# A change to a kernel

A Trainium2 kernel in raw Bass. Each change is traced through the code before it is run; then its result is given, and at the end why.

## The inputs

From the reference program:

~~~python
kernel_name = 'mk_decoder_preln_d1_seqx_r4_af5c03'
~~~

The reference program's inputs, by name, type and shape:

~~~text
x: float32 [8, 256, 512]
ctx_2048: float32 [8, 256, 512]
L0_attn_Wq: float32 [512, 512]
L0_attn_Wkv: float32 [512, 512]
L0_attn_Wo: float32 [512, 512]
L0_attn_bo: float32 [512]
L0_xattn_ssm_kernel: float32 [32, 512]
L0_xattn_D: float32 [32]
L0_ffn_gate_w: float32 [64, 512]
L0_ffn_e_bias: float32 [64]
L0_ffn_w1: float32 [64, 256, 512]
L0_ffn_w2: float32 [64, 512, 256]
L0_ffn_shared_up_w: float32 [1024, 512]
L0_ffn_shared_down_w: float32 [512, 1024]
~~~

## The kernel

This version passes the check below. Parts that the changes do not touch are left out, as marked.

~~~python
import numpy as np
from contextlib import ExitStack
import concourse.bass as bass
from concourse import mybir
P = 128
B, S, D = 8, 256, 512
T = B * S
NT = T // P
DC = D // P
H, KVH, HD = 16, 8, 32
NEG = -1e9
WIN, GLOB = 128, 64
# ... lines 13 to 17 left out
E, K, NG, TKG, CAP, I = 64, 6, 8, 4, 128, 256
SHD = 1024
ROWS = T + P
XW = D + E
EPS = 1e-5
ODD, EVEN = list(range(1, NT, 2)), list(range(0, NT, 2))
# ... lines 24 to 26 left out
class Fills:
    def __init__(self, before, names, times=1):
        self.before, self.at, per = list(before), {}, [0] * NBANK
        for name, bank in names:
# ... lines 31 to 34 left out
        self.after = [a + times * b for a, b in zip(before, per)]
    def bank(self, name):
        return self.at[name][0]
    def free(self, name, i=0):
        bank, n = self.at[name]
        return (self.before[bank] + n + 1) + i * self.per[bank]
    def drained(self, name, i=0):
        return self.free(name, i) + 1
    def all_drained(self, bank):
        return self.after[bank] + 1
    def filled(self, name, i=0):
        bank, n = self.at[name]
        return (self.before[bank] + n + 1) + i * self.per[bank]
def program(nc, a, out):
# ... lines 49 to 53 left out
    xrows = nc.dram_tensor("token_rows", (ROWS, XW), f32, kind="Internal").ap()
    ctx = ExitStack()
    with ctx:
# ... lines 57 to 61 left out
        QT2 = sb("features_T", [P, DC, T])
        x3T = QT2
# ... lines 64 to 82 left out
        arena = sb("arena", [P, AREA])
# ... lines 84 to 141 left out
        suT = carve([DC, SHD])
        sdT = carve([SHD // P, D])
# ... lines 144 to 147 left out
        W = carve([NT, E], at=9216)
# ... lines 149 to 159 left out
        key = carve([T // 2], at=13312)
# ... lines 161 to 164 left out
        rev = carve([T // 2], at=4096)
        slotno = carve([P], rows=E)
        hid = carve([SHD // P, D], at=0)
        hlate = carve([SHD // P // 2, D], at=6144)
        late = x3T.rearrange("p c (g b h t) -> p c g b h t", g=2, b=4, h=2)
        UE, NY = 8, 4
        GROUP = 2 * UE
        TILE_LINKS = {2: "first", 11: "late", GROUP - 1: "second"}
        xg = carve([UE, XW], at=8192)
# ... lines 174 to 178 left out
        htile = carve([SHD // P, 2 * P], at=0)
# ... lines 180 to 185 left out
        full = [sem(f"bank{k}_filled") for k in range(NBANK)]
        empt = [sem(f"bank{k}_drained") for k in range(NBANK)]
# ... lines 188 to 231 left out
        gates_ready = sem("gates_ready")
        gates_written = sem("gates_written")
# ... lines 234 to 293 left out
                rot(("first", 3), ("end", "mid"), ("end", 1))
        for part in ("xT", "qk", "kqT"):
            prepared_fills(part)
        FA0 = Fills([0] * NBANK, names)
        FA = []
        for i in range(PAIRS):
            names = []
            pair_fills(i)
            FA.append(Fills(FA[-1].after if FA else FA0.after, names))
        FA1 = FA[-1]
        FQ = Fills(FA1.after, [(("x2T", t), 4 + t % 4) for t in range(NT)])
        names = [(("o", t), 4 + k % 4) for k, t in enumerate(ODD)]
        names += [(("x3T", t), 4 + k % 4) for k, t in enumerate(ODD)]
        names += [(("logit", 0), 3), (("logit", 1), 3), (("logit", 2), 2)]
        names += [(("selT", q), 4 + q) for q in range(2)]
        FC = Fills(FQ.after, names)
        names = []
        for c in range(2):
            names += [(("up", c, j), j % 4) for j in range(SHD // P)]
        names += [(("dn", j), 4 + j) for j in range(4)]
        names += [(("idxT",), 0)]
        FS = Fills(FC.after, names)
        FE = Fills(FS.after, [(("xgT", s), s % 2) for s in range(UE)] + [(("h", s), 2 + s % 2) for s in range(UE)]
                   + [(("tile_up", k), 6) for k in range(2)] + [(("late",), 6)] + [(("tile_dn",), 7)],
                   E // UE)
        HEAD_LOOPS = SH // NTR - 4
        ASIDE = {19: ("o", 0), 20: ("o", 1), 21: ("o", 2), 22: ("o", 3),
                 28: ("x", 0), 29: ("x", 1), 30: ("x", 2), 31: ("x", 3)}
        aside_turn = {h: k for k, h in enumerate(sorted(ASIDE))}
        def aside_banks(h):
            return 4 * (h % 2) + 2, 4 * (h % 2) + 3
        def by_logit_part(v, part):
            g, first, end = ((0, 0, NT // 2), (1, 0, NX), (1, NX, NT // 2))[part]
            return v.rearrange("p (k g) e -> p g k e", g=2)[:, g, first:end, :]
        def late_rounds(end):
            return (4, 8) if end else (4, 14)
        block = ctx.enter_context(nc.Block())
        @block.sync
        def _(sp):
            for u in range(4):
                sp.dma_start(X[:, home(u), :], a["x"][u * P:(u + 1) * P, :]).then_inc(tile_loaded[u], 16)
            def load(dst, name, s):
                sp.dma_start(dst, a[name]).then_inc(s, 16)
            sp.wait_ge(tile_loaded[1], 16)
            load(wq, "wq", w_loaded)
            load(wkv, "wkv", w_loaded)
            load(rope, "rope", tables_loaded)
            load(bias, "bias", tables_loaded)
            load(bo, "bo", tables_loaded)
            load(wo, "wo", tables_loaded)
            load(kpad[:, P:], "kern", small_loaded)
            load(dcol[:], "skip", small_loaded)
            for s in (*empt, *conv_used, *conv_filled, *y_filled, *y_ready, hsq_ready):
                sp.sem_inc(s, 1)
            sp.sem_inc(scatter_landed, 5)
            sp.sem_inc(conv_done, 2)
            sp.wait_ge(tables_loaded, 16 * 4)
            for i in range(1, PAIRS):
                if i > 1:
                    sp.wait_ge(x_loaded, i * 32 - 32)
                for g in range(2):
                    sp.dma_start(by_parity[:, g, 2 * i:2 * i + 2, :],
                                 rows_by_parity(a["x"])[:, g, 2 * i:2 * i + 2, :]).then_inc(x_loaded, 16)
            sp.wait_ge(consts_ready, 1)
            sp.dma_start(out[T:ROWS, :], zeros[:]).then_inc(zero_written, 16)
            sp.dma_start(xrows[T:ROWS, 0:D], zeros[:]).then_inc(zero_written, 16)
            sp.dma_start(xrows[T:ROWS, D:XW], zeros[:, 0:E]).then_inc(zero_written, 16)
            sp.wait_ge(pad_ready, 1)
            sp.dma_start(toep[:], kpad[:]).then_inc(toep_written, 16)
            sp.wait_ge(full[FA1.bank(("vmid",))], FA1.filled(("vmid",)))
            sp.wait_ge(toep_written, 16)
            toep_v = bass.AP(toep.tensor, 1, [[P + D, SH], [1, P], [1, D]])
            with sp.Fori(0, SH // NTR) as i:
                for s in range(NTR):
                    sp.wait_ge(conv_filled[s], i + 1)
                    sp.wait_ge(toep_written, 16)
                    sp.dma_start(tring[:, s:s + 1, :], toep_v[ds(i * NTR + s, 1), :, :].rearrange("h p d -> p h d"))\
                      .then_inc(head_loaded[s], 16)
                    sp.dma_start(cring[:, s, :, :].rearrange("p m i -> p (m i)"),
                                 a["ctxE"][ds((i * NTR + s) * P, P), :]).then_inc(head_loaded[s], 16)
# ... lines 374 to 381 stand in the diff
                sp.wait_ge(x3_written[k], 16 * (NT // 2 // NX))
            for s in range(UE):
# ... lines 384 to 389 stand in the diff
                        sp.dma_start(rows_by_parity(out[0:T, :])[:, 0, first:last + 1, :],
                                     X[:, first:last + 1, :]).then_inc(out_written, 16)
                if s >= AHEAD:
                    sp.wait_ge(scatter_begun, s - AHEAD + 1)
                load_expert(s, 0)
            with sp.Fori(1, E // UE) as i:
                for s in range(UE):
                    sp.wait_ge(scatter_begun, i * UE + (s - AHEAD + 1))
                    load_expert(s, i)
            sp.wait_ge(added, 16 * (E + len(TILE_LINKS)))
        @block.gpsimd
        def _(pool):
            G.memset(ident[:], 0.0)
            G.memset(minus_half[:], -0.5)
            G.memset(minus_one[:], -1.0)
            G.memset(zeros[:], 0.0)
            G.memset(kpad[:, 0:P], 0.0)
            G.drain()
            G.affine_select(out=ident[:], in_=ident[:], compare_op=ALU.not_equal, fill=1.0, base=0,
                            pattern=[[-1, P]], channel_multiplier=1).then_inc(consts_ready, 1)
            def ln1_rstd(i):
                for k, u in enumerate((slice(0, 2), slice(2, 4)) if i == 0 else (slice(0, 4),)):
                    pool.wait_ge(stats_ready, i + 1 + (k if i == 0 else 1))
                    G.tensor_tensor(rstd1[:, u], rstd1[:, u], minus_half[:, u], ALU.pow).then_inc(rstd_ready, 1)
            def add_bias(i):
                pool.wait_ge(xln_ready, i * 4 + 4)
                xt = by_parity[:, :, 2 * i:2 * i + 2, :]
                G.tensor_tensor(xt, xt, bo.unsqueeze(1).unsqueeze(1).broadcast_to((P, 2, 2, D)), ALU.add)\
                 .then_inc(bo_added, 1)
            def rotate(F, n):
                for m in range(3):
                    for f in "kq":
                        pool.wait_ge(empt[F.bank((f, m))], F.drained((f, m), n))
                    G.tensor_tensor(roped[:, m, :], by_cos[:, m, :], by_sin[:, m, :], ALU.add).then_inc(rope_ready, 1)
            def softmax(b, c, i):
                pool.wait_ge(inverse_ready, i * 4 + (2 * b + c + 1))
                for q in range(QB):
                    e = prob[:, b, 4 * c:4 * c + 4, q, :]
                    G.tensor_tensor(e, e, rinv[:, b, 4 * c:4 * c + 4, q:q + 1].broadcast_to((P, 4, P)), ALU.mult)\
                     .then_inc(prob_ready, 1)
            def attention(F, n, i, more):
                softmax(0, 0, i)
                if more:
                    ln1_rstd(i + 1)
                softmax(0, 1, i)
                softmax(1, 0, i)
                softmax(1, 1, i)
                if more:
                    rotate(F, n)
                    add_bias(i + 1)
            ln1_rstd(0)
            rotate(FA0, 0)
            pool.wait_ge(tables_loaded, 16 * 4)
            add_bias(0)
            pool.wait_ge(consts_ready, 1)
            one_hot = [ident[:, 32 * k:32 * k + B].unsqueeze(2).broadcast_to((P, B, 64)) for k in range(4)]
            G.tensor_tensor(pick, one_hot[0], one_hot[1], ALU.add)
            for k in (2, 3):
                G.drain()
                G.tensor_tensor(pick, pick, one_hot[k], ALU.add)
            pool.wait_ge(small_loaded, 32)
            G.tensor_tensor(kpad[:, P:P + 1], kpad[:, P:P + 1], dcol[:], ALU.add).then_inc(pad_ready, 1)
            for i in range(PAIRS):
                attention(FA[i], 0, i, i < PAIRS - 1)
            def pair_products(s, i):
                pool.wait_ge(head_loaded[s], i * 32 + 32)
                pool.wait_ge(conv_filled[s], i + 1)
                c = cring[:, s, :, 0:SD]
                two = c.rearrange("p m (u k) -> p m u k", k=2)
                rows = kvb[:, s, :, :].rearrange("p m (u n) -> p m u n", u=4)
                M = DC * B
                G.tensor_tensor(rows[:, :, :, 5:9], c[:, :, 0:4].unsqueeze(3).broadcast_to((P, M, 4, 4)),
                                c[:, :, 4:8].unsqueeze(2).broadcast_to((P, M, 4, 4)), ALU.mult)
                G.tensor_tensor(rows[:, :, :, 0:2], two[:, :, :, 0:1].broadcast_to((P, M, 4, 2)), two, ALU.mult)
                G.tensor_tensor(rows[:, :, :, 2], two[:, :, :, 1], two[:, :, :, 1], ALU.mult)
                for h in range(2):
                    ins = G.tensor_tensor(rows[:, :, 2 * h:2 * h + 2, 3:5],
                                          c[:, :, 4 * h:4 * h + 2].unsqueeze(3).broadcast_to((P, M, 2, 2)),
                                          c[:, :, 4 * h + 2:4 * h + 4].unsqueeze(2).broadcast_to((P, M, 2, 2)),
                                          ALU.mult)
                ins.then_inc(kv_ready, 1)
            def half_sums(s, i):
                pool.wait_ge(conv_used[s], i + 2)
                pv = prodb[:, s % 2, 2 * B:, :, :].rearrange("p m j k -> p (m j) k")
                G.tensor_tensor(halfsum[:, s % 2].rearrange("p m j k -> p (m j) k"), pv[:, :, 0:4], pv[:, :, 4:8],
                                ALU.add).then_inc(half_ready, 1)
            pair_products(0, 0)
            pair_products(1, 0)
            for k, tiles in enumerate((slice(0, NT - 4), slice(NT - 4, NT))):
                pool.wait_ge(stats2_ready, k + 1)
                G.tensor_tensor(rstd[:, tiles], rstd[:, tiles], minus_half[:, tiles], ALU.pow).then_inc(rstd2_ready, 1)
            def add_even(h):
                pool.wait_ge(aside_drained, aside_turn[h] + 1)
                for k in range(2):
                    at = home(2 * (2 * ASIDE[h][1] + k))
                    ins = G.tensor_tensor(X[:, at, :], X[:, at, :], oeven[:, k, :], ALU.add)
                ins.then_inc(even_added, 1)
            def rstd3(parity, n, first=0, end=NT // 2):
                pool.wait_ge(stats3_ready, n)
                r = rstd[:].rearrange("p (k g) -> p g k", g=2)[:, parity, first:end]
                G.tensor_tensor(r, r, minus_half[:, first:end], ALU.pow).then_inc(rstd3_ready, 1)
            with pool.Fori(0, HEAD_LOOPS) as i:
                for s in range(NTR):
                    pair_products((s + 2) % NTR, i + (s + 2) // NTR)
                    half_sums(s, i)
            for h in range(HEAD_LOOPS * NTR, SH):
                if h + 2 < SH:
                    pair_products((h + 2) % NTR, (h + 2) // NTR)
                half_sums(h % NTR, h // NTR)
                if ASIDE.get(h + 1, " ")[0] == "o":
                    add_even(h + 1)
                if h == 24:
                    rstd3(0, 1)
            rstd3(1, 2, 0, NX)
            rstd3(1, 3, NX, NT // 2)
            G.drain()
            for h in range(2):
                G.iota(rev[h * E:(h + 1) * E, :], [[-1, T // 2]], base=T - h * (T // 2), channel_multiplier=0,
                       allow_small_or_imprecise_dtypes=True)
            G.iota(slotno, [[1, P]], base=0, channel_multiplier=0, allow_small_or_imprecise_dtypes=True)
            G.drain()
            for k in range(4):
                G.iota(tile_rows[32 * k:32 * k + 32, 0:2], [[T // 8, 2]], base=32 + 64 * k, channel_multiplier=1,
                       allow_small_or_imprecise_dtypes=True)
            for k in range(4):
                G.iota(tile_rows[32 * k:32 * k + 32, 2:3], [[0, 1]], base=T // 8 + 64 * k, channel_multiplier=1,
                       allow_small_or_imprecise_dtypes=True)
            G.drain().then_inc(rev_ready, 1)
            def square(dst, src):
                G.tensor_tensor(dst, src, src, ALU.mult).then_inc(hid_ready, 1)
# ... lines 520 to 532 stand in the diff
            G.drain()
            width = E // 2
            G.tensor_tensor(t2[:, :, 0:width], W[:, :, 0:width], W[:, :, width:2 * width], ALU.add)
            G.drain()
            while width > 1:
                width //= 2
                G.tensor_tensor(t2[:, :, 0:width], t2[:, :, 0:width], t2[:, :, width:2 * width], ALU.add)
                G.drain()
            G.tensor_scalar(cnt, t2[:, :, 0], 1e-20, None, ALU.add)
            G.drain()
            G.tensor_tensor(cnt, cnt, minus_one[:], ALU.pow)
            G.drain()
# ... lines 545 to 550 stand in the diff
            pool.wait_ge(gates_written, 16)
            pool.wait_ge(zero_written, 16 * 3)
            pool.wait_ge(idx_ready, 1)
            def gather(s):
                pool.indirect_dma_start(xg[:, s, :], None, xrows, bass.IndirectOffsetOnAxis(ap=idxg[:, s:s + 1], axis=0))\
                    .then_inc(xg_loaded[s], 16)
            def scatter(s, i, before):
                pool.wait_ge(y_ready[s % NY], i * (UE // NY) + (s // NY + 2))
                if before is not None:
                    pool.wait_ge(added, before)
                    pool.sem_inc(scatter_landed, 1)
                pool.indirect_dma_start(out, bass.IndirectOffsetOnAxis(ap=idxs[:, s % NY:s % NY + 1], axis=0),
                                        ysb[:, s % NY, :], None, compute_op=ALU.add).then_inc(added, 16)
                if before is not None:
                    pool.wait_ge(scatter_begun, i * UE + s)
                G.tensor_tensor(begun_mark[:], minus_half[:, 0:1], minus_half[:, 0:1], ALU.mult).then_inc(scatter_begun, 1)
            def scatter_tiles(which, before):
                if which == "late":
                    g, rows = 2, late_out
                    pool.wait_ge(late_ready, E // UE)
                else:
                    g = ("first", "second").index(which)
                    rows = tiles_out[:, g, :, :]
                    pool.wait_ge(tile_ready, 4 * g + 4)
                pool.wait_ge(added, before)
                pool.sem_inc(scatter_landed, 1)
                pool.indirect_dma_start(out.rearrange("(r t) d -> r (t d)", t=4),
                                        bass.IndirectOffsetOnAxis(ap=idxt[:, g:g + 1], axis=0),
                                        rows.rearrange("p t d -> p (t d)"), None, compute_op=ALU.add)\
                    .then_inc(added, 16)
            last = E // GROUP - 1
            for s in range(UE):
                gather(s)
            pool.wait_ge(upper_written, 16 * 2)
            pool.wait_ge(out_written, 16 * 2)
            scatter(0, 0, None)
            def group(j, more):
                tiles = 0
                for r in range(GROUP):
                    n = r + 1
                    if not more and n in TILE_LINKS:
                        scatter_tiles(TILE_LINKS[n], j * (16 * GROUP) + 16 * (n + tiles))
                        tiles += 1
                    if n < GROUP:
                        scatter(n % UE, j * 2 + n // UE, j * (16 * GROUP) + 16 * (n + tiles))
                    elif more:
                        scatter(0, j * 2 + 2, j * (16 * GROUP) + 16 * GROUP)
                    if more or r < UE:
                        gather(r % UE)
            with pool.Fori(0, last) as j:
                group(j, True)
            group(last, False)
        @block.scalar
        def _(act):
            def load(dst, name, s):
                act.dma_start(dst, a[name]).then_inc(s, 16)
            def evacuate(fills, name, i, dst, src, scale=None):
                bank = fills.bank(name)
                act.wait_ge(full[bank], fills.filled(name, i))
                kw = {} if scale is None else {"scale": scale}
                A.activation(dst, src, ACT.Copy, **kw).then_inc(empt[bank], 1)
            def quad(bank, rows=P):
                return ps[0:rows, bank, :].rearrange("p (c t) -> p c t", c=4)
            def exps(b, c, i):
                for k in range(4 * c, 4 * c + 4):
                    act.wait_ge(max_ready, i * 16 + (8 * b + k + 1))
                    for q in range(QB):
                        ins = A.activation(prob[:, b, k, q, :], prob[:, b, k, q, :], ACT.Exp,
                                           bias=negmax[:, b, k, q:q + 1], scale=1.0,
                                           accum_out=rowsum[:, b, k, q:q + 1])
                    ins.then_inc(exp_ready, 1)
            def probs_T(F, n, b, c):
                for q in (0, 2):
                    name = ("pT", b, c, q)
                    evacuate(F, name, n, pT[:, 4 * c:4 * c + 4, q, :], quad(F.bank(name)))
            def by_token(o):
                return o.rearrange("p r (q t) -> p r q t", t=64)
            def by_block(bank):
                return ps[:, bank, 0:QB * P].rearrange("p (q r t) -> p r q t", q=QB, r=2)
            def attended(F, n, b):
# ... lines 631 to 635 left out
            def tokens_T(F, n):
                for u in range(4):
                    name = ("xT", u)
                    src = quad(F.bank(name))
                    if u == 2:
                        act.wait_ge(full[F.bank(name)], F.filled(name, n))
# ... lines 642 to 645 left out
            def middle_v(F, n):
                bank = F.bank(("vmid",))
                act.wait_ge(full[bank], F.filled(("vmid",), n))
# ... lines 649 to 652 left out
            def qk_T(F, n):
                bank = F.bank(("kT", 0))
                act.wait_ge(full[bank], F.filled(("kT", 0), n))
# ... lines 656 to 691 left out
            act.wait_ge(empt[FQ.bank(name)], FQ.drained(name))
# ... lines 693 to 703 left out
            def evacuate_even(h):
# ... lines 705 to 708 left out
                for k, bank in enumerate(aside_banks(h)):
# ... lines 710 to 712 left out
                    else:
                        ins = A.activation(x3T[:, :, t * P:(t + 1) * P], quad(bank), ACT.Copy)
                ins.then_inc(aside_drained, 1)
            def store_even(n):
                act.wait_ge(x3e_ready, n + 1)
                for k in range(2):
                    t = 2 * (2 * n + k)
                    act.dma_start(xrows[t * P:(t + 1) * P, 0:D], x3e[:, k, :]).then_inc(x3e_written, 16)
# ... lines 721 to 730 left out
            def hidden_out(c, j):
                bank = FS.bank(("up", c, j))
                act.wait_ge(full[bank], FS.filled(("up", c, j)))
                if c == 0:
                    dst, src = hid[:, j, :], ps[:, bank, :]
                else:
                    src = ps[:, bank, :].rearrange("p (m b) -> p b m", b=4)
                    dst = late[:, j, 0, :, 0, :] if j < 4 else hlate[:, j - 4, :].rearrange("p (b m) -> p b m", b=4)
                A.activation(dst, src, ACT.Relu).then_inc(empt[bank], 1)
            def logits_out(part):
                bank = FC.bank(("logit", part))
                act.wait_ge(full[bank], FC.filled(("logit", part)))
# ... lines 743 to 746 left out
            act.wait_ge(full[FC.bank(("o", ODD[-1]))], FC.filled(("o", ODD[-1])))
            logits_out(0)
            hidden_out(0, 0)
            for k, t in enumerate(ODD):
                name = ("x3T", t)
                evacuate(FC, name, 0, x3T[:, :, t * P:(t + 1) * P], quad(FC.bank(name)))
# ... lines 753 to 756 left out
            act.dma_start(rows_by_parity(out[0:T, :])[:, 1, :, :], by_parity[:, 1, :, :]).then_inc(upper_written, 16)
            act.wait_ge(even_added, NT // 4)
            act.dma_start(rows_by_parity(out[0:T, :])[:, 0, 4:8, :], X[:, 4:8, :]).then_inc(upper_written, 16)
            for c in range(2):
                for j in range(2 if c == 0 else 0, SHD // P):
                    hidden_out(c, j)
            with act.Fori(0, E // GROUP) as j:
                for r in range(GROUP):
                    s, i = r % UE, j * 2 + r // UE
                    evacuate(FE, ("xgT", s), i, xgT[:, s % 2, :, :], quad(FE.bank(("xgT", s))))
                    if r in (3, 5, 7, 9):
# ... lines 768 to 770 left out
                        act.wait_ge(full[6], FE.filled(("tile_up", q % 2), j * 2 + q // 2))
# ... lines 772 to 774 left out
                    act.wait_ge(full[bank], FE.filled(("h", s), i))
# ... lines 776 to 779 left out
        def _(dve):
            def heads(v):
                return v.rearrange("p (h d) -> p h d", d=HD)
            def scores_out(F, n, b, c):
                for g in range(4 + 1):
                    if g < 4:
                        bank = F.bank(("s", b, c, g))
                        dve.wait_ge(full[bank], F.filled(("s", b, c, g), n))
# ... lines 788 to 792 left out
                    if g:
                        dve.wait_ge(empt[F.bank(("s", b, c, g - 1))], F.drained(("s", b, c, g - 1), n))
                        V.tensor_reduce(negmax[:, b, 4 * c + g - 1, :], prob[:, b, 4 * c + g - 1, :, :],
                                        axis=AX.X, op=ALU.max, negate=True).then_inc(max_ready, 1)
            def probs_T(F, n, b, c):
                name = ("pT", b, c, 1)
                bank = F.bank(name)
                dve.wait_ge(full[bank], F.filled(name, n))
# ... lines 801 to 805 left out
            def attended(F, n, b, c=1):
                name = ("pv", b, c)
                bank = F.bank(name)
                dve.wait_ge(full[bank], F.filled(name, n))
# ... lines 810 to 812 left out
            def token_sums(F, n, i):
                for u in range(4):
                    dve.wait_ge(empt[F.bank(("xT", u))], F.drained(("xT", u), n))
# ... lines 816 to 820 left out
            def value_means(F, n):
                bank = F.bank(("vmean",))
                dve.wait_ge(full[bank], F.filled(("vmean",), n))
                V.tensor_scalar(vmean, ps[:, bank, 0:2 * B].rearrange("p (c b) -> p c b", c=2).unsqueeze(2)
                                .broadcast_to((P, 2, 4, B)), 1.0 / S, None, ALU.mult).then_inc(empt[bank], 1)
            def first_rows(F, n, j):
                bank = F.bank(("first", j))
                dve.wait_ge(bo_added, j + 1)
                dve.wait_ge(full[bank], F.filled(("first", j), n))
# ... lines 830 to 833 left out
            def first_stats(F, n, j):
                bank = F.bank(("first", j))
                dve.wait_ge(empt[bank], F.drained(("first", j), n))
                G, middle = (FA[j + 1], ("wo", "mid")) if j < PAIRS - 1 else (F, ("end", "mid"))
                dve.wait_ge(empt[G.bank(middle)], G.drained(middle))
                for b in range(2):
                    V.bn_stats(stats[:, 4 * j + 2 * b, :], X[:, home(4 * j + 2 * b), :])
            def project(F, key, part, i):
# ... lines 842 to 844 left out
                dve.wait_ge(full[bank], F.filled((key, part)))
# ... lines 846 to 853 left out
            def ln2_stats(F, key, part, i):
                bank = F.bank((key, part))
                dve.wait_ge(empt[bank], F.drained((key, part)))
# ... lines 857 to 891 left out
            def upper_v(F, n):
                bank = F.bank(("vhi",))
                dve.wait_ge(full[bank], F.filled(("vhi",), n))
# ... lines 895 to 898 left out
            def rotate(F, n, m):
# ... lines 900 to 903 left out
                dve.wait_ge(full[bank], F.filled(("q", m), n))
# ... lines 905 to 913 left out
                dve.wait_ge(full[bank], F.filled(("k", m), n))
# ... lines 915 to 919 left out
            def upper_keys(F, n):
                for b in range(2):
                    name = ("kT", 1 + b)
                    bank = F.bank(name)
                    dve.wait_ge(full[bank], F.filled(name, n))
# ... lines 925 to 1009 left out
            def features_T(t):
                bank = FQ.bank(("x2T", t))
                dve.wait_ge(full[bank], FQ.filled(("x2T", t)))
                V.tensor_copy(QT2[:, :, t * P:(t + 1) * P], ps[:, bank, :].rearrange("p (c t) -> p c t", c=4))\
                 .then_inc(empt[bank], 1)
            for t in range(2, NT):
                if t == NT - 4:
                    dve.wait_ge(rstd2_ready, 2)
                if t >= 4:
                    dve.wait_ge(full[FQ.bank(("x2T", t - 4))], FQ.filled(("x2T", t - 4)))
# ... lines 1020 to 1051 left out
            def ln3_variances(parity, first=0, end=NT // 2):
                V.drain()
                for t in (EVEN, ODD)[parity][first:end]:
# ... lines 1055 to 1091 left out
            def odd_sums(first, end):
                for k in range(first, end + 1):
                    if k < end:
                        t = ODD[k]
                        bank = FC.bank(("o", t))
                        dve.wait_ge(full[bank], FC.filled(("o", t)))
                        V.tensor_tensor(X[:, home(t), :], X[:, home(t), :], ps[:, bank, :], ALU.add).then_inc(empt[bank], 1)
                    if k > first:
                        before = ODD[k - 1]
                        dve.wait_ge(empt[FC.bank(("o", before))], FC.drained(("o", before)))
                        ln3_stats(before)
                ln3_variances(1, first, end)
            def odd_ln3(first, end):
                dve.wait_ge(rstd3_ready, 2 if first == 0 else 3)
                for k in range(first, end):
                    if k >= NX:
                        before = ("x3T", ODD[k - NX])
                        dve.wait_ge(full[FC.bank(before)], FC.filled(before))
                        dve.wait_ge(x3_written[k % NX], 16 * (k // NX))
                    ln3(x3[:, k % NX, :], ODD[k]).then_inc(x3_ready[k % NX], 1)
# ... lines 1112 to 1119 left out
            V.memset(W, 1.0)
            V.drain()
            V.memset(W[:, :, 0:1], 0.0)
            for k in range(3):
                part = by_logit_part(t1, k)
                dve.wait_ge(empt[FC.bank(("logit", k))], FC.drained(("logit", k)))
# ... lines 1126 to 1187 left out
            V.tensor_tensor_scan(t2.rearrange("p t e -> p (t e)"), W.rearrange("p t e -> p (t e)"), flat5, 0.0,
# ... lines 1189 to 1202 left out
            for q in range(2):
                bank = FC.bank(("selT", q))
                dve.wait_ge(full[bank], FC.filled(("selT", q)))
# ... lines 1206 to 1208 left out
            def best_keys(dst, src, rounds):
                for r in rounds:
                    left = src[:, 8 * r:T // 2]
# ... lines 1212 to 1216 left out
            def shared_out(j):
                bank = FS.bank(("dn", j))
                dve.wait_ge(full[bank], FS.filled(("dn", j)))
# ... lines 1220 to 1234 left out
            V.tensor_scalar(idxf, kvals, -1.0, float(T), ALU.mult, ALU.add)
# ... lines 1236 to 1240 left out
            bank = FS.bank(("idxT",))
            dve.wait_ge(full[bank], FS.filled(("idxT",)))
# ... lines 1243 to 1248 left out
            def hidden_squared(s, i):
                bank = FE.bank(("h", s))
                dve.wait_ge(empt[bank], FE.drained(("h", s), i))
# ... lines 1252 to 1262 left out
            def experts(j, count, end=False):
                for r in range(1, count + 1):
                    if r < GROUP - 1 or not end:
                        hidden_squared((r + 1) % UE, j * 2 + (r + 1) // UE)
                    if r in (11, 14):
                        b = (r - 11) // 3
                        dve.wait_ge(full[7], FE.filled(("tile_dn",), j * 2 + b))
# ... lines 1270 to 1274 left out
                    if r - 1 in late_rounds(end):
                        half = late_rounds(end).index(r - 1)
                        dve.wait_ge(full[6], FE.filled(("late",), j * 2 + half))
# ... lines 1278 to 1281 left out
                    if r in (2, 4, 6, 8):
                        q = r // 2 - 1
                        dve.wait_ge(empt[6], FE.drained(("tile_up", q % 2), j * 2 + q // 2))
# ... lines 1285 to 1293 left out
        def _(pe):
# ... lines 1295 to 1298 left out
            def wait_drained(F, n, names, then):
# ... lines 1300 to 1304 left out
                for bank, name in latest.items():
                    if bank != F.bank(then):
                        pe.wait_ge(empt[bank], F.drained(name, n))
# ... lines 1308 to 1368 left out
            def project(F, key, part, i):
                for b in range(2):
                    if b == part or part == "mid":
                        for c in range(2):
                            name = ("pv", b, c)
                            pe.wait_ge(empt[FA[i].bank(name)], FA[i].drained(name))
# ... lines 1375 to 1412 left out
            def qk_T_out(F, n):
                for m in range(3):
                    for f in ("kT", "qT"):
                        pe.wait_ge(empt[F.bank((f, m))], F.drained((f, m), n))
# ... lines 1417 to 1508 left out
            def logits(t):
                if t in ODD:
                    name = ("x3T", t)
                    pe.wait_ge(empt[FC.bank(name)], FC.drained(name))
                part, k = (0, t // 2) if t in EVEN else (1 + t // 2 // NX, t // 2 % NX)
                bank = fill(FC, ("logit", part))
                ins = product(ps[:, bank, k * E:(k + 1) * E],
                              [(x3T[:, c, t * P:(t + 1) * P], gwT[:, c, :]) for c in range(DC)])
                if t in (EVEN[-1], ODD[NX - 1], ODD[-1]):
                    ins.then_inc(full[bank], 1)
            def shared_up(c, js):
                tiles = [x3T[:, k, :].rearrange("p (a h t) -> p a h t", h=2, t=P)[:, 4 * c:4 * c + 4, 0, :] for k in range(DC)]
                for j in js:
                    bank = fill(FS, ("up", c, j))
                    product(ps[:, bank, :].rearrange("p (a t) -> p a t", t=P),
                            [(suT[:, k, j * P:(j + 1) * P], tiles[k]) for k in range(DC)]).then_inc(full[bank], 1)
            def shared_down(js):
                pe.wait_ge(hid_ready, SHD // P)
                for j in js:
                    bank = fill(FS, ("dn", j))
                    product(ps[:, bank, :], [(hid[:, k, j * P:(j + 1) * P], sdT[:, k, :])
                                             for k in range(SHD // P)]).then_inc(full[bank], 1)
            def transpose_odd(first, end):
                for k in range(first, end):
                    t = ODD[k]
                    bank = fill(FC, ("x3T", t))
# ... lines 1535 to 1538 left out
                    if k > first:
                        logits(ODD[k - 1])
                logits(ODD[end - 1])
# ... lines 1542 to 1548 left out
            for t in ODD:
                bank = fill(FC, ("o", t))
# ... lines 1551 to 1557 left out
            shared_up(0, range(2, SHD // P))
            shared_up(1, range(2))
            pe.wait_ge(sel_ready, 1)
            for q in range(2):
                bank = fill(FC, ("selT", q))
# ... lines 1563 to 1566 left out
            shared_up(1, range(2, SHD // P))
            shared_down(range(3))
            bank = fill(FS, ("dn", 3))
            for k in range(SHD // P):
                if k == SHD // P // 2:
                    pe.wait_ge(idxf_ready, 1)
                    at = fill(FS, ("idxT",))
                    TE.transpose(ps[:, at, 0:E], idxf, ident[0:E, 0:E]).then_inc(full[at], 1)
                ins = TE.matmul(ps[:, bank, :], hid[:, k, 3 * P:4 * P], sdT[:, k, :], start=(k == 0),
                                stop=(k == SHD // P - 1))
# ... lines 1577 to 1583 left out
            def hidden(s, i):
                pe.wait_ge(empt[FE.bank(("xgT", s))], FE.drained(("xgT", s), i))
# ... lines 1586 to 1597 left out
            def tile_part(r, j):
                rows = [x3T[:, c, :].rearrange("p (g k h m a) -> p g h a k m", g=2, k=4, h=2, a=2)
# ... lines 1600 to 1617 left out
            def late_part(j, half):
                pe.wait_ge(hid_ready, 2 * (SHD // P))
                bank = fill(FE, ("late",), j * 2 + half)
                for b in range(2):
                    ins = product(ps[:, bank, b * P:(b + 1) * P],
                                  [(late[:, k % 4, k // 4, 2 * half + b, 0, :], sdT[:, k, ds(j * P, P)])
                                   for k in range(SHD // P)])
# ... lines 1625 to 1628 left out
            for k in (4, 5):
                pe.wait_ge(empt[k], FS.all_drained(k))
# ... lines 1631 to 1667 left out
def kernel(x, ctx_2048, L0_attn_Wq, L0_attn_Wkv, L0_attn_Wo, L0_attn_bo, L0_xattn_ssm_kernel, L0_xattn_D,
# ... lines 1669 to 1680 left out
    arrays = {
        "x": C(np.asarray(x).reshape(T, D)),
# ... lines 1683 to 1687 left out
        "suT": chunked(np.asarray(L0_ffn_shared_up_w).T), "sdT": chunked(np.asarray(L0_ffn_shared_down_w).T),
        "gwT": chunked(np.asarray(L0_ffn_gate_w).T),
# ... lines 1690 to 1698 left out
    return r.results[0]["out"][:T].reshape(B, S, D)
~~~

## The check

Each version is built for the chip and then run in the instruction-level simulator with its race detector on. The run must end, and the outputs must be finite and agree with the reference within bounds. A version can fail by a data race, a semaphore race, a deadlock, NaN or inf, wrong values, a read of memory that it has not written, or a refusal by the build. The simulator fills memory that was never written with NaN and refuses most reads of bytes that still belong to an earlier tile.

## Change 1, to the kernel above

~~~diff
--- before.py
+++ after.py
@@ -374,8 +374,6 @@
             for k, t in enumerate(ODD):
                 sp.wait_ge(x3_ready[k % NX], k // NX + 1)
                 sp.dma_start(xrows[t * P:(t + 1) * P, 0:D], x3[:, k % NX, :]).then_inc(x3_written[k % NX], 16)
-            sp.wait_ge(gates_ready, 1)
-            sp.dma_start(xrows[0:T, D:XW].rearrange("(t p) c -> p t c", p=P), W).then_inc(gates_written, 16)
             def load_expert(s, i):
                 sp.dma_start(wring[s], a["wexp"][ds((i * UE + s) * P, P), :]).then_inc(wexp_loaded[s], 16)
             for k in range(NX):
@@ -384,6 +382,8 @@
                 if s == 4:
                     sp.wait_ge(upper_written, 16 * 2)
                 if s == 6:
+                    sp.wait_ge(gates_ready, 1)
+                    sp.dma_start(xrows[0:T, D:XW].rearrange("(t p) c -> p t c", p=P), W).then_inc(gates_written, 16)
                     for first, last in ((0, 1), (2, 3)):
                         name = ("dn", last)
                         sp.wait_ge(empt[FS.bank(name)], FS.drained(name))
@@ -520,13 +520,6 @@
             for j in range(SHD // P):
                 pool.wait_ge(empt[FS.bank(("up", 0, j))], FS.drained(("up", 0, j)))
                 square(hid[:, j, :], hid[:, j, :])
-            for j in range(SHD // P):
-                pool.wait_ge(empt[FS.bank(("up", 1, j))], FS.drained(("up", 1, j)))
-                if j < 4:
-                    square(late[:, j, 0, :, 0, :], late[:, j, 0, :, 0, :])
-                else:
-                    pool.wait_ge(full[FS.bank(("up", 1, SHD // P - 1))], FS.filled(("up", 1, SHD // P - 1)))
-                    square(late[:, j - 4, 1, :, 0, :], hlate[:, j - 4, :].rearrange("p (b t) -> p b t", b=4))
             by_half = lambda v: v.rearrange("p (h k) e -> p k h e", h=2)
             pool.wait_ge(sel_ready, 1)
             G.tensor_tensor(by_half(W), sel, by_half(t1), ALU.mult)
@@ -545,6 +538,13 @@
             G.tensor_tensor(W, W, cnt.unsqueeze(2).broadcast_to((P, NT, E)), ALU.mult)
             G.drain()
             G.tensor_scalar(W, W, 2.5, None, ALU.mult).then_inc(gates_ready, 1)
+            for j in range(SHD // P):
+                pool.wait_ge(empt[FS.bank(("up", 1, j))], FS.drained(("up", 1, j)))
+                if j < 4:
+                    square(late[:, j, 0, :, 0, :], late[:, j, 0, :, 0, :])
+                else:
+                    pool.wait_ge(full[FS.bank(("up", 1, SHD // P - 1))], FS.filled(("up", 1, SHD // P - 1)))
+                    square(late[:, j - 4, 1, :, 0, :], hlate[:, j - 4, :].rearrange("p (b t) -> p b t", b=4))
             for k in range(NX):
                 pool.wait_ge(x3_written[k], 16 * (NT // 2 // NX))
             pool.wait_ge(x3e_written, 16 * (NT // 2))
~~~

### Trace

1. The diff, hunk by hunk.
 - SP: the `gates_ready` wait and the store of `W` into `xrows[0:T, D:XW]` leave their place before the expert loads.
 - SP: both reappear at `s == 6`, ahead of the two `out_written` stores.
 - Pool: the eight `late`/`hlate` squares (`hid_ready`, banks of `("up", 1, j)`) leave the place before the gate arithmetic.
 - Pool: they reappear after the `gates_ready` increment, before the `x3_written` waits.

2. Does SP close a circle? Pool gathers only after `pool.wait_ge(gates_written, 16)`, and that store now follows `load_expert(0..5)`. If `AHEAD` were 5 or less, the load at s=5 would wait for `scatter_begun` of at least 1, which `scatter(0, 0, None)` supplies after the gathers. The value of `AHEAD` is left out. However, Pool already waits `out_written, 16 * 2` before that scatter, and both increments come from the same `s == 6` branch. A load below s=6 waiting for a scatter would therefore already hang the passing version, so `AHEAD` is at least 6. At s=6 the branch stands before `if s >= AHEAD`, so the store goes out first. No circle there.

3. Can `gates_ready` itself need something later on SP? The gate arithmetic needs `sel_ready` and the eight `("up", 0, j)` drains. Those come from ScalarE and VectorE work on logits, not from expert loads. At s=4 SP waits `upper_written, 32`, which ScalarE issues after `even_added`, whose increments come from the head tail well before the gates. No printed line makes gates depend on an expert load.

4. Do the Pool squares block anyone? `hid_ready` goes 1..8 for `hid`, as before, and `shared_down` waits for 8. The late ones raise it to 16, which `late_part` demands with `2 * (SHD // P)`. `late_part` is in the expert rounds. The up banks are released by ScalarE (`hidden_out` increments `empt[bank]`), not by Pool, so PE does not stall while Pool works on gates. The increments keep the same order and total.

5. Is a square still correct at its new place? For j=0..3 it waits for the ScalarE drain of `("up", 1, j)` and squares in place. For j=4 it also waits `full` of `("up", 1, 7)`, so PE has finished reading the `x3T` columns before `late[:, 0, 1, ...]` is overwritten. At j=7 the same waits stand. They moved with the block.

6. Arena overlap: `hlate` is 4 × 512 floats, 6144..8192. `W` is 16 × 64 = 1024 floats, 9216..10240. `hid` is 0..4096, `rev` 4096..5120, `xg` 8 × 576 = 4608 floats, 8192..12800. So `hlate` meets none of these, but the gate temporaries could meet it: the places of `t1`, `t2`, `sel` are left out. `sel` and `t1` were read after all `hlate` writes in the passing version, so they cannot lie there. `t2` is not fixed by that argument; between `W` at 10240 and `key` at 13312 there is room for exactly three 1024-float arrays, which suits it without proving it.

7. `xg` overlaps `W`: the gathers write 8192..12800 while the store reads `W`. `pool.wait_ge(gates_written, 16)` precedes every gather, and 16 is the full count of one DMA; the Trainium skill's DMA page says the full increment means the data has landed. The `xrows` gate columns are likewise written before being gathered. `zero_written` concerns rows from T on, so it is disjoint.

8. Were drains lost? After the last gate multiply the next Pool work reads `late` and `hlate`, not `W`; SP reads `W` behind the increment attached to that multiply. The first gate multiply reads `sel` and `t1`, not `hid`. Consumers of the late squares wait on `hid_ready` 16.

9. Loads 0..5 now run while gates are computed. Could `wring` cover `t1`, `t2`, `sel` or `W`? The placement of `wring` is left out. The printed guards before the loads are `x3_written` and, from s=4, `upper_written`, which suggest slots over `x3` and `X`, freed by those waits. By `x3_ready` the head loops are over, since `rstd3(1, ...)` on Pool follows them and feeds `odd_ln3`. No printed line puts `wring` on gate memory; this stays the open risk.

10. Weighing: the counts, the circle at s=6 and `xg` over `W` all close. The riskiest new access is the early `load_expert` write, ordered by the `x3_written` and `upper_written` waits; its addresses are unseen. If it fails, a data race there is the likely form. A pass is forecast.

Verdict before the run: it passes the check (chance of passing: 68 in 100).

### Result

The version failed with a data race.

~~~text
RaceCondition: Single-core race (core 0)
WRITE(arena) without proper synchronization with prior op READ(arena) which is PE instruction #1477, but this WRITE is only synchronized with PE instructions through #1464. The current op is SDMA packets on HWDGE queue of SP (qSPDynamicHW) engines 0,1,2,3,4,5,6,7,8,9,10,11,12,13,14,15 (#96 on engine 0).
Prior Instruction I-6114 :  PE Matmult wait:S[x3_slot0_ready]>=2 out=[dt.float32@ps_set+2048:[[4096, 128], [1, 128]]] in=[dt.float32@ident_set:[[128, 128], [1, 128]], dt.float32@arena_set+22656:[[34400, 128], [1, 128]]] start_tensor_calc=True stop_tensor_calc=True is_transpose=True tile_size=(128, 128) tile_position=(0, 0) 
Current Instruction I-216 :  SP DMACopy out=[dt.float32@arena_set+20992:[[34400, 128], [1, 2048]]] in=[dt.float32@wexp_set+524288:[[2048, 128], [1, 2048]]] queue=qSPDynamicHW mode=Copy oob_is_err=True cce_op=AluOpType.bypass single_packet=False ant_dge_precooked=True  update:S[expert_weights_slot2_loaded]+=16
~~~

## Trying a fix

The write at arena 20992 takes 2048 columns of `wexp` from 524288 = 2·128·2048: `load_expert(2, 0)`, ending at 23040. The read at 22656 is PE #1477, a transpose waiting for `x3_slot0_ready` 2, thus of a second-use `x3` slot 0. SP's ordering reaches only PE #1464. Its `x3_written` waits show that the stores to `xrows` finished reading `x3`; PE reads the same slots independently. Moving `gates_ready` behind these loads removed the order through the logits. Step 9 wrongly takes `x3_written` as freeing the slots. SP needs PE's last odd transpose: `full` of `("x3T", ODD[-1])`. PE completes in order, so one wait covers every earlier transpose, and no load need wait for the gates. Put before the load loop, it guards every slot over `x3`.

~~~diff
--- before.py
+++ after.py
@@ -375,4 +375,6 @@
                 sp.wait_ge(x3_ready[k % NX], k // NX + 1)
                 sp.dma_start(xrows[t * P:(t + 1) * P, 0:D], x3[:, k % NX, :]).then_inc(x3_written[k % NX], 16)
+            name = ("x3T", ODD[-1])
+            sp.wait_ge(full[FC.bank(name)], FC.filled(name))
             def load_expert(s, i):
                 sp.dma_start(wring[s], a["wexp"][ds((i * UE + s) * P, P), :]).then_inc(wexp_loaded[s], 16)
~~~

The last odd fill orders all PE reads of `x3` before the expert loads. Its transpose needs `x3_ready`, not an expert load, so no circle appears; later increments of that `full` bank come from PE in order. The gate store stays at `s == 6` and no count changes. The remaining risk is unseen: an early slot over selection scratch, or another reader that `gates_ready` covered. The printed placements leave room below the loads, so a pass is more likely. Chance of passing: 70 in 100.

The patched version passed the check.

The run confirms the wait on `full`; the patched version was not run on a chip. It cures the fault, giving up the overlap of loads 0 to 3 with the last odd transposes; loads 4 and 5 follow the `upper_written` wait, and ScalarE issues those stores only after it has waited for every odd `x3T` fill. "no load need wait for the gates" fits loads 0 to 5; loads 6 and 7 still follow `gates_ready`. "room below the loads" is a guess: other slots' addresses are left out. Any of loads 0 to 3 whose slot misses `x3` waits needlessly.

## Why change 1 failed

The deciding rule is that a DMA may overwrite a buffer only after all its readers; the race message shows an overwrite that lacks this order. VectorE's `x3_ready` starts both readers of a tile, SP's store and PE's transpose, and nothing makes the store wait for that transpose.

In the passing kernel gates depend on all logits, and for an odd tile `logits(t)` waits until its `x3T` is drained. The engines and DMA are independent, so a chip could also transpose expert weights into `x3T`.

The trace in hindsight. Step 9 went wrong. It suspected `wring` over `x3` rightly, then wrote that the slots are "freed by those waits". It assumed that `x3_written` covers all readers of `x3`, while that semaphore is incremented only by SP's store to `xrows`.

The printed code shows the second reader. Before reusing a slot, `odd_ln3` waits both `full[FC.bank(before)]` for the PE transpose and `x3_written[k % NX]` for the store. SP had kept only the second; the patched version adds the first. Step 10 repeated the mistake by calling the early load "ordered by the `x3_written` and `upper_written` waits", though it named the right access and the right form of failure. For load 2 the `upper_written` wait orders nothing, since SP reaches that wait only at s=4.

Step 1 noted that the `gates_ready` wait leaves its place, but step 9 asked only whether the loads after it could cover gate memory, and no step asked whether that wait had also ordered PE's reads of `x3`. Step 3 asked only the reverse, whether gates need the loads. It also credited the `("up", 0, j)` drains to work on logits, while they are ScalarE's evacuations of PE's `shared_up` products; its conclusion stands.

To carry over. When a wait moves later on a queue, list every access it used to precede, and for each reused buffer check that the waits left, directly or through other engines, cover all its earlier readers and writers; here the readers were the storing DMA and the PE transposes.
